# A change to a kernel

A Trainium2 kernel in raw Bass. Each change is traced through the code before it is run; then its result is given, and at the end why.

## The inputs

From the reference program:

~~~python
kernel_name = 'mk_xattn_seq_d2_seqx_r2_eb1a96'
~~~

The reference program's inputs, by name, type and shape:

~~~text
x: float32 [4, 1024, 1024]
ctx_2048: float32 [4, 64, 1024]
mask_Bx1xSxS2_ff0: float32 [4, 1, 1024, 64]
mask_BxS2_bf1: bool [4, 64]
L0_xattn_Wq: float32 [1024, 1024]
L0_xattn_bq: float32 [1024]
L0_xattn_Wk: float32 [1024, 256]
L0_xattn_bk: float32 [256]
L0_xattn_Wv: float32 [1024, 256]
L0_xattn_bv: float32 [256]
L0_xattn_Wo: float32 [1024, 1024]
L0_xattn_bo: float32 [1024]
L0_xattn_gamma: float32 [1024]
L0_xattn_beta: float32 [1024]
L1_xattn_Wq: float32 [1024, 1024]
L1_xattn_Wk: float32 [1024, 1024]
L1_xattn_Wv: float32 [1024, 1024]
L1_xattn_Wo: float32 [1024, 1024]
L1_xattn_ln_gamma: float32 [1024]
L1_xattn_ln_beta: float32 [1024]
L1_xattn_gate: float32 [1]
~~~

## The kernel

This version passes the check below. Parts that the changes do not touch are left out, as marked.

~~~python
from contextlib import ExitStack
import concourse.bass as bass
from concourse import mybir
F32 = mybir.dt.float32
F32R = mybir.dt.float32r
U8 = mybir.dt.uint8
ALU = mybir.AluOpType
ACT = mybir.ActivationFunctionType
AX_X = mybir.AxisListType.X
P = 128
BATCH, SEQ, D = 4, 1024, 1024
KEYS = 64
TOKENS = BATCH * SEQ
KT = D // P
BLK = 512
NBLK = TOKENS // BLK
TPB = BLK // P
NTILE = TOKENS // P
HALF = 512
H0, KVH0 = 32, 8
HD0 = D // H0
GRP = H0 // KVH0
# ... lines 23 to 28 left out
CTX = BATCH * KEYS
def f32(ap):
    return ap.bitcast(F32)
def three(nc, out, a, b, start, stop):
    nc.tensor.matmul(out, a[1], b[0], start=start, stop=False)
    nc.tensor.matmul(out, a[0], b[1], start=False, stop=False)
    return nc.tensor.matmul(out, a[0], b[0], start=False, stop=stop)
# ... lines 36 to 38 left out
UNITS = NBLK * KT
SLOTS = 2 * NTILE
CHUNK = 256
NCHUNK = TOKENS // CHUNK
TAB, LEAD = 6, 4
def after(eng, sem, n):
    if n > 0:
        eng.wait_ge(sem, n)
def program(nc, ps, ident, d, w):
    with ExitStack() as mem:
        def at(name, kb, shape, dt=F32):
            return nc.alloc_sbuf_tensor_at(name, shape, dt, offset=BASE + int(kb * 1024))
        def sem(name):
            return mem.enter_context(nc.semaphore("a_" + name))
# ... lines 53 to 56 left out
        xT = [[at(f"xT{i}{x}", 64 + 32 * i + 16 * j, [P, KT, BLK], F32R) for j, x in enumerate("hl")] for i in range(2)]
        xTr = [at(f"xT{i}r", 80 + 32 * i, [P, KT, BLK]) for i in range(2)]
        xr = [at(f"xr{i}", o, [P, TPB, D // TPB]) for i, o in enumerate((144, 148, 194, 198))]
        ctx = at("ctx", 96, [P, 2, D])
        ctxT = [at(f"ctxT{x}", 104 + 8 * j, [P, KT, CTX], F32R) for j, x in enumerate("hl")]
        wkr, wvr = at("wk0r", 168, [P, KT, KV0]), at("wv0r", 152, [P, KT, KV0])
        wk = [at("wk0h", 176, [P, KT, KV0], F32R), at("wk0l", 168, [P, KT, KV0], F32R)]
        wv = [at("wv0h", 184, [P, KT, KV0], F32R), at("wv0l", 152, [P, KT, KV0], F32R)]
        kst = [at(f"kst{h}", 136 + 2 * h, [P, BATCH, 2, KEYS], F32R) for h in range(2)]
        vst = [at(f"vst{r}", 140 + 2 * r, [P, KVH0, 2, HD0], F32R) for r in range(2)]
        kf, vf = at("kf", 202, [P, 2, CTX]), at("vf", 204, [P, 2, KV0])
        qs = [[at(f"qs{i}{x}", 152 + 4 * i + 2 * j, [P, TPB, P], F32R) for j, x in enumerate("hl")] for i in range(2)]
        kb = [at(f"kb{i}", 160 + 2 * i, [P, GRP, 2, KEYS], F32R) for i in range(2)]
        vb = [at(f"vb{i}", 164 + 2 * i, [P, 2, 2, P], F32R) for i in range(2)]
        pr = [at(f"pr{i}", 168 + 4 * i, [P, GRP, TPB, KEYS]) for i in range(2)]
        pTr = [at(f"pT{i}r", 176 + 8 * i, [P, 2, GRP, P]) for i in range(2)]
        pT = [[at(f"pT{i}h", 180 + 8 * i, [P, 2, GRP, P], F32R), at(f"pT{i}l", 176 + 8 * i, [P, 2, GRP, P], F32R)]
              for i in range(2)]
# ... lines 75 to 78 left out
        oc = [at(f"ocr{i}", o + 8, [P, KT, CHUNK]) for i, o in enumerate((128, 96))]
        oT = [[at(f"oc{i}h", o, [P, KT, CHUNK], F32R), at(f"oc{i}l", o + 8, [P, KT, CHUNK], F32R)]
              for i, o in enumerate((128, 96))]
        xb = [at(f"xb{i}", 144 + 4 * i, [P, D]) for i in range(2)]
        y = [at(f"y{i}", 32 + 4 * i, [P, D]) for i in range(3)]
        gam0, bet0, bo0 = at("gam0", 44, [P, D]), at("bet0", 48, [P, D]), at("bo0", 52, [P, D])
# ... lines 85 to 92 stand in the diff
        bd = [[at(f"bd{i}{x}", 180 + 2 * i + j, [P, BATCH, KEYS], F32R) for j, x in enumerate("hl")]
              for i in range(2)]
        ost = [at(f"ost{i}", 184 + 4 * i, [P, 2, HALF]) for i in range(3)]
        def pieces(name, places):
            hi = [at(f"{name}{c}h", o, [P, 2, HALF], F32R) for c, o in enumerate(places)]
# ... lines 98 to 104 stand in the diff
        xd, x2r = at("xd", 176, [P, TPB, D // TPB]), at("x2r", 192, [P, KT, P])
        x2T = [at(f"x2T{x}", 188 + 4 * j, [P, KT, P], F32R) for j, x in enumerate("hl")]
        prob, pd = at("prob", 128, [P, H1, KEYS]), at("pd", 108, [P, TPB, D // TPB])
        pd0 = at("pd0", 140, [P, TPB, D // TPB])
        probr = [at(f"prob{i}r", o + 4, [P, KT, P]) for i, o in enumerate((144, 96))]
        probT = [[at(f"probT{i}{x}", o + 4 * j, [P, KT, P], F32R) for j, x in enumerate("hl")] for i, o in enumerate((144, 96))]
# ... lines 111 to 114 left out
        bq, bk, bv_row, brow = part(0, KT), part(8, 2), at("bv", 128, [P, KV0]), at("brow", 129, [KT + 2, P])
# ... lines 116 to 123 left out
        Q = [ps[:, HALF * i:HALF * (i + 1)] for i in range(2)]
        S, TR = [ps[:, 1024:2048], ps[:, 2048:3072]], ps[:, 2048:3072]
        V = [ps[:, 3072 + HALF * i:][:, :HALF] for i in range(2)]
        C2 = ps[:, 0:2048]
        O, TT = Q, S[0]
        PJ = [TR[:, HALF * i:][:, :CTX] for i in range(2)]
        X = [V] + [[t[:, HALF * i:HALF * (i + 1)] for i in range(2)] for t in (TT, TR)]
# ... lines 131 to 137 left out
        w_ld, x_ld, k_ld, v_ld, o_st = sems("w_ld", 4), sems("x_ld", 4), sems("k_ld", 2), sems("v_ld", 2), sems("o_st", 2)
# ... lines 139 to 143 left out
        oc_ld, xb_ld, y_st, wt_ld, w1_ld, ost_st = (sems("oc_ld", 2), sems("xb_ld", 2), sems("y_st", 3), sems("wt_ld", 2),
                                                    sems("w1_ld", 2), sems("ost_st", 6))
        n_ld, n_stat, n_aggr, n_coef, n_applied, n_st, n_back, n_turned, n_raw, n_hi, n_lo = (sem(n) for n in (
            "n_ld n_stat n_aggr n_coef n_applied n_st n_back n_turned n_raw n_hi n_lo").split())
        (c1_ld, set_, gated, a_hi, a_loe, a_loo, b_hi, b_loe, b_loo, a_free, b_free, xd_ld, x2_turned, x2_hi, x2_lo,
         keys, k_read, maxed1, centered1, exped1, summed1, recips1, probs1, p1_st, pd_ld, p1_turned, p1_hi, p1_lo, o1_done,
         out_done) = (sem(n) for n in (
# ... lines 151 to 165 stand in the diff
        def wo_groups(u):
            return (u - (UNITS - 7),) if UNITS - 7 <= u <= UNITS else ()
# ... lines 168 to 175 left out
        def table(h):
            return divmod(h - LEAD, TAB) if 0 <= h - LEAD < TAB * KT else (None, None)
# ... lines 178 to 181 left out
        def sync(sp):
# ... lines 183 to 216 left out
            def store_v():
                for r in range(2):
                    sp.wait_ge(v_hi, r + 1)
                    sp.wait_ge(v_lo, r + 1)
                    for h in range(2):
                        sp.dma_start(d["kv"][h, :, :, :, P + 64 * r:P + 64 * (r + 1)].rearrange("b p g c -> (b p) g c"),
                                     f32(vst[r][:, 4 * h:4 * (h + 1)]).rearrange("p g x d -> p g (x d)")).then_inc(vv_st, 16)
# ... lines 224 to 228 left out
            def load_v(u):
                t, g = divmod(u, KT)
                for a in range(4):
                    sp.dma_start(f32(vb[u % 2][32 * a:32 * (a + 1), :, :, 32 * a:32 * (a + 1)]).rearrange("p c x d -> p (c x) d"),
                                 d["kv"][g // 4, t // 2, :, g % 4, P:].rearrange("p (q d) -> p q d", d=HD0))\
# ... lines 234 to 249 stand in the diff
                    sp.wait_ge(o_st[i], 64 * 4 * (t + 1))
                after(sp, o_done, 4 * (c - 1))
                sp.dma_start(oc[c % 2][:], d["o"][t, :, :, CHUNK * a:CHUNK * (a + 1)].rearrange("g p c -> p g c"))\
                    .then_inc(oc_ld[c % 2], 16)
            def load_res(n):
                after(sp, y_done, 2 * (n - 1))
                sp.dma_start(xb[n % 2][:], d["x"][P * n:P * (n + 1), :]).then_inc(xb_ld[n % 2], 16)
# ... lines 257 to 263 stand in the diff
                    sp.wait_ge(n_turned, 2)
                after(sp, outer, 16 * (f - 1) + 8)
# ... lines 266 to 282 left out
            def store_x2(n):
                sp.wait_ge(normed, n + 1)
                sp.dma_start(d["x2"][P * n:P * (n + 1), :], y[n % 3][:]).then_inc(y_st[n % 3], 16)
            def slot(u):
                t, g = divmod(u, KT)
                if u == 64:
                    sp.wait_ge(q_done, UNITS)
                    for dst, name in ((bo0, "bo0"), (gam0, "gamma0"), (bet0, "beta0")):
# ... lines 291 to 307 stand in the diff
                if 4 <= u < UNITS + 4:
                    v = u - 4
                    sp.wait_ge(o_ev, v + 1)
# ... lines 311 to 418 left out
            def layer1(u):
                b, m = divmod(u, KT)
                if u == 0:
# ... lines 422 to 424 left out
                    for c in (2, 4, 5, 6, 7):
# ... lines 426 to 432 stand in the diff
                    for c in range(4):
# ... lines 434 to 468 left out
        def tensor(pe):
            def turn_ctx():
                for k in range(KT):
                    for r in range(2):
                        last = nc.tensor.transpose(C2[:, CTX * k + P * r:][:, :P], ctx[:, r, P * k:P * (k + 1)], ident[:])
                last.then_inc(ctx_t, 1)
            def turn_norm(i):
                pe.wait_ge(s_read, UNITS)
                pe.wait_ge(n_back, 64)
                after(pe, n_raw, i)
# ... lines 479 to 485 stand in the diff
            turn_ctx()
            pe.wait_ge(b_ld, 32)
            nc.tensor.transpose(PJ[0][:, :KT + 2], brow[:], ident[:KT + 2, :KT + 2]).then_inc(b_turned, 1)
            pe.wait_ge(ctx_lo, 4)
            pe.wait_ge(kv_lo, 1)
            for h in range(2):
                for k in range(KT):
# ... lines 493 to 505 stand in the diff
                    if ks[0] == 0:
                        if g == 0:
                            pe.wait_ge(x_lo, 4 * (t + 1))
                        after(pe, q_lo, u - 1)
                    for k in ks:
                        if t == 0 and k == 0:
                            pe.wait_ge(wq_lo, g + 1)
                        last = three(nc, Q[u % 2], [wq[x][:, k, P * g:P * (g + 1)] for x in (0, 1)],
# ... lines 514 to 521 stand in the diff
                    pe.wait_ge(k_ld[v % 2], 16 * GRP * (v // 2 + 1))
                    after(pe, s_read, v - 1)
                    if v == 1:
                        pe.wait_ge(vfull, 2)
                    for m in range(TPB):
                        last = three(nc, S[v % 2][:, 256 * m:256 * (m + 1)], [qs[v % 2][x][:, m] for x in (0, 1)],
                                     [kb[v % 2][:, :, x] for x in (0, 1)], True, True)
                    last.then_inc(scores, 1)
                if u < UNITS:
                    query(range(6, KT))
                else:
# ... lines 533 to 547 stand in the diff
                n, half = divmod(h, 2)
                c, a = divmod(n, 2)
                if h % 4 == 0:
                    pe.wait_ge(oc_lo, 2 * c + 4)
                if h < 2:
                    pe.wait_ge(wo_lo, 4 * (h + 1))
                after(pe, y_done, h - 1)
                for k in range(KT):
                    last = three(nc, O[half], [oT[c % 2][x][:, k, P * a:P * (a + 1)] for x in (0, 1)],
# ... lines 557 to 579 stand in the diff
                else:
                    for r in pairs(s):
                        if r == 0:
                            pe.wait_ge(o_ev, UNITS)
# ... lines 584 to 625 left out
            def output(u):
# ... lines 627 to 631 left out
                for c in range(KT):
# ... lines 633 to 637 left out
                    for k in range(2):
                        last = three(nc, O1[n], [probT[u % 2][x][:, 2 * q + k] for x in (0, 1)],
                                     [B[x][c][:, k] for x in (0, 1)], q == 0 and k == 0, q == 3 and k == 1)
                    if q == 3:
                        last.then_inc(o1_done, 1)
                    elif m == KT - 1:
# ... lines 644 to 649 stand in the diff
            for u in range(2, NTILE):
# ... lines 651 to 654 left out
        def project(pe, f, i):
            pe.wait_ge(n_lo, 2)
            pe.wait_ge(wT_lo, 2 * f + i + 1)
            after(pe, bd_lo, 2 * (f - 1) + i + 1)
            for k in range(KT):
                last = three(nc, PJ[i], [wT[x][:, k] for x in (0, 1)], [normT[x][:, k] for x in (0, 1)], k == 0, k == KT - 1)
            last.then_inc(proj, 1)
        def scalar(act):
            def split_x(n):
                act.wait_ge(x_turned, n + 1)
                t, m = divmod(n, TPB)
                c = slice(P * m, P * (m + 1))
                nc.scalar.copy(xT[t % 2][0][:, :, c], xTr[t % 2][:, :, c]).then_inc(x_hi, 1)
            def split_wq(g):
                c = slice(P * g, P * (g + 1))
                act.wait_ge(w_ld[g // 2], 16)
                nc.scalar.copy(wq[0][:, :, c], wqr[:, :, c]).then_inc(wq_hi, 1)
            def split_wo(g):
                c = slice(P * g, P * (g + 1))
                act.wait_ge(w_ld[g // 2], 32)
                act.wait_ge(q_done, UNITS - KT + g + 1)
                nc.scalar.copy(wo[0][:, :, c], wor[:, :, c]).then_inc(wo_hi, 1)
# ... lines 677 to 695 left out
            act.dma_start(bv_row[:], row(w["bv0"], KV0)).then_inc(bv_ld, 16)
            act.wait_ge(ctx_t, 1)
            for i in range(4):
                nc.scalar.copy(ctxT[0][:, 2 * i:2 * i + 2, :], C2[:, HALF * i:HALF * (i + 1)]).then_inc(ctx_hi, 1)
            act.wait_ge(b_turned, 1)
# ... lines 701 to 739 stand in the diff
                                         bias=bq[:, u % KT:u % KT + 1]).then_inc(q_hi, 1)
# ... lines 741 to 761 left out
            def diagonal(f, i):
                act.wait_ge(proj, 2 * f + i + 1)
                after(act, outer, 16 * (f - 1) + 8 * (i + 1))
                nc.scalar.copy(bd[i][0][:].rearrange("p b (r i) -> p b r i", r=2),
                               PJ[i].rearrange("p (r b i) -> p b r i", r=2, b=BATCH)).then_inc(bd_hi, 1)
            def out_slot(h):
# ... lines 768 to 781 stand in the diff
                    elif s == 2:
                        act.wait_ge(wo1_turned, f + 1)
                        after(act, outer, 16 * f)
                        nc.scalar.copy(woT[0][:], TT).then_inc(wo1_hi, 1)
# ... lines 786 to 805 left out
            def split_ab(which, b, c):
                act.wait_ge(ab_ld[c // 2], 96 * b + 64 * which + 32)
                if which == 0 and c < KT - 1:
                    act.wait_ge(a_free, (KT - 1) * (b - 1) + c + 1)
                elif which == 0:
                    act.wait_ge(keys, KT * b)
                elif b and c % 4 == 3:
                    act.wait_ge(o1_done, 2 * KT * b - 1 + c // 4)
                elif b:
# ... lines 815 to 821 stand in the diff
            def split_x2(u):
                act.wait_ge(x2_turned, u + 1)
                nc.scalar.copy(x2T[0][:], x2r[:]).then_inc(x2_hi, 1)
# ... lines 825 to 848 left out
            for c in range(2):
                split_ab(1, 0, c)
# ... lines 851 to 857 stand in the diff
                if m == KT - 1 and b + 1 < BATCH:
# ... lines 859 to 870 left out
        def vector(dve):
# ... lines 872 to 877 left out
            def split_x(n):
                t, m = divmod(n, TPB)
                c = slice(P * m, P * (m + 1))
                dve.wait_ge(x_hi, n + 1)
                nc.vector.tensor_tensor(xT[t % 2][1][:, :, c], xTr[t % 2][:, :, c], f32(xT[t % 2][0][:, :, c]),
                                        ALU.subtract).then_inc(x_lo, 1)
# ... lines 884 to 888 left out
            def split_wq(g):
                c = slice(P * g, P * (g + 1))
                dve.wait_ge(wq_hi, g + 1)
                nc.vector.tensor_tensor(wq[1][:, :, c], wqr[:, :, c], f32(wq[0][:, :, c]), ALU.subtract).then_inc(wq_lo, 1)
            def split_wo(g):
                c = slice(P * g, P * (g + 1))
                dve.wait_ge(wo_hi, g + 1)
                nc.vector.tensor_tensor(wo[1][:, :, c], wor[:, :, c], f32(wo[0][:, :, c]), ALU.subtract).then_inc(wo_lo, 1)
            def norm_stats(i):
                r, n = divmod(i, 2)
                dve.wait_ge(n_ld, 32 + 64)
                nc.vector.bn_stats(cst[:, r, n], ctxe[:, r, HALF * n:HALF * (n + 1)]).then_inc(n_stat, 1)
            for i in range(4):
                split_ctx(ctxT, i, i + 1)
            dve.wait_ge(kv_hi, 1)
# ... lines 904 to 931 stand in the diff
                if 2 <= u < UNITS + 2:
                    v = u - 2
                    dve.wait_ge(exped, v + 1)
# ... lines 935 to 937 left out
                    after(dve, probs, v)
# ... lines 939 to 946 stand in the diff
                        nc.vector.bn_aggr(cmv[:, r], cst[:, r]).then_inc(n_aggr, 1)
# ... lines 948 to 982 left out
            def diagonal(f, i):
                dve.wait_ge(bd_hi, 2 * f + i + 1)
                nc.vector.tensor_tensor(bd[i][1][:].rearrange("p b (r i) -> p b r i", r=2),
                                        PJ[i].rearrange("p (r b i) -> p b r i", r=2, b=BATCH),
                                        f32(bd[i][0][:]).rearrange("p b (r i) -> p b r i", r=2), ALU.subtract).then_inc(bd_lo, 1)
            def out_slot(h):
# ... lines 989 to 1002 stand in the diff
                        diagonal(f, 1)
# ... lines 1004 to 1015 left out
                if half == 1:
                    dve.wait_ge(st_done, 2 * (n + 1))
# ... lines 1018 to 1023 stand in the diff
                        for i in range(0 if r < 4 else 1, 2):
                            after(dve, *place(f, r, i))
                        if r < 4:
                            nc.vector.tensor_copy(ost[(8 * f + r) % 3][:].rearrange("p e (b h s) -> p e b h s", b=BATCH, h=2)[:, :, :, 1],
# ... lines 1028 to 1033 stand in the diff
                src = Ar[c] if b == 0 and which == 0 else raw[c]
                nc.vector.tensor_tensor(M[1][c][:], src[:], f32(M[0][c][:]), ALU.subtract).then_inc(b_loo if which else a_loo, 1)
# ... lines 1036 to 1054 left out
            def finish(u):
                dve.wait_ge(x_ld[u % 4], 64 * NTILE // 4 + 16 * (u // 4 + 1))
                for n in range(2):
                    dve.wait_ge(o1_done, 2 * u + n + 1)
# ... lines 1059 to 1064 stand in the diff
                nc.vector.transpose(probr[u % 2][:].rearrange("p k (t j) -> p t k j", t=TPB),
                                    (pd if u else pd0)[:].rearrange("p t (i k) -> p t k i", k=KT)).then_inc(p1_turned, 1)
            def prepare(h):
                if h == 16:
# ... lines 1069 to 1072 left out
                    for b in range(BATCH):
# ... lines 1074 to 1079 stand in the diff
                    dve.wait_ge(gated, 1)
            for u in range(UNITS + SLOTS):
# ... lines 1082 to 1087 left out
                if u >= UNITS:
                    out_slot(u - UNITS)
# ... lines 1090 to 1099 stand in the diff
                if m == KT - 1 and b + 1 < BATCH:
# ... lines 1101 to 1110 left out
                if m == 1:
# ... lines 1112 to 1120 stand in the diff
            nc.gpsimd.memset(ident[:], 0.0).then_inc(ones, 1)
# ... lines 1122 to 1127 left out
            for i in range(2):
# ... lines 1129 to 1141 stand in the diff
                pool.wait_ge(n_coef, 1)
# ... lines 1143 to 1175 left out
            def chunk_lo(c, i, size=4):
                part_ = slice(size * i, size * (i + 1))
                pool.wait_ge(oc_hi, (2 * c + 2 if c else 0) + i + 1)
                nc.gpsimd.tensor_tensor(oT[c % 2][1][:, part_], oc[c % 2][:, part_], f32(oT[c % 2][0][:, part_]),
                                        ALU.subtract).then_inc(oc_lo, 1)
# ... lines 1181 to 1195 left out
            def out_slot(h):
# ... lines 1197 to 1212 left out
                later = h % 4 == 1 and 1 < h // 4 + 1 < NCHUNK
                if later and not seam:
                    chunk_lo(h // 4 + 1, 0)
                if half == 1:
# ... lines 1217 to 1225 stand in the diff
                src = Ar[c] if b == 0 and which == 0 else raw[c]
                nc.gpsimd.tensor_tensor(M[1][c][:], src[:], f32(M[0][c][:]), ALU.subtract).then_inc(b_loe if which else a_loe, 1)
# ... lines 1228 to 1230 left out
            def prob_lo(u):
                pool.wait_ge(p1_hi, u + 1)
                nc.gpsimd.tensor_tensor(probT[u % 2][1][:], probr[u % 2][:], f32(probT[u % 2][0][:]), ALU.subtract).then_inc(p1_lo, 1)
# ... lines 1234 to 1244 left out
            for u in range(UNITS + SLOTS):
# ... lines 1246 to 1250 left out
                slot(u)
# ... lines 1252 to 1262 stand in the diff
                    for c in (0, 2, 4):
                        low(0, b + 1, c)
# ... lines 1265 to 1290 left out
def build(nc, i, out):
    d = {
        "o": nc.dram_tensor("o_scratch", [NBLK, KT, P, BLK], F32).ap(),
        "x2": nc.dram_tensor("x2_scratch", [TOKENS, D], F32).ap(),
        "kv": nc.dram_tensor("kv_scratch", [2, BATCH, HD0, GRP, 2 * P], F32).ap(),
        "a": nc.dram_tensor("a_scratch", [BATCH, D, D], F32).ap(),
        "b": nc.dram_tensor("b_scratch", [BATCH // 2, KT, 2, P, D], F32).ap(),
        "x": i["x"].rearrange("b s d -> (b s) d"),
        "ctx": i["ctx_2048"].rearrange("b s d -> (b s) d"),
        "p": nc.dram_tensor("p_scratch", [2, P, D], F32).ap(),
        "norm": nc.dram_tensor("norm_scratch", [CTX, D], F32).ap(),
# ... lines 1302 to 1310 left out
    with ExitStack() as mem:
        ident = mem.enter_context(nc.sbuf_tensor("ident", [P, P], F32))
        ps = mem.enter_context(nc.psum_tensor("ps", [P, 8 * HALF], F32))
# ... lines 1314 to 1333 left out
~~~

## The check

Each version is built for the chip and then run in the instruction-level simulator with its race detector on. The run must end, and the outputs must be finite and agree with the reference within bounds. A version can fail by a data race, a semaphore race, a deadlock, NaN or inf, wrong values, a read of memory that it has not written, or a refusal by the build. The simulator fills memory that was never written with NaN and refuses most reads of bytes that still belong to an earlier tile.

## Change 1, to the kernel above

~~~diff
--- before.py
+++ after.py
@@ -85,8 +85,9 @@
         ctxn, ctxe = at("ctxn", 194, [P, 2, D]), at("ctxe", 128, [P, 2, D])
         normTr = at("normTr", 120, [P, KT, CTX])
         normT = [at(f"normT{x}", 112 + 8 * j, [P, KT, CTX], F32R) for j, x in enumerate("hl")]
-        wt = [at(f"wt{i}", 56 + 4 * i, [P, D]) for i in range(2)]
+        wt = [at(f"wt{i}", 56 + 4 * i, [P, TPB, D // TPB]) for i in range(2)]
         wT = [at(f"wT{x}", 152 + 4 * j, [P, KT, P], F32R) for j, x in enumerate("hl")]
+        wTr = at("wTr", 200, [P, KT, P])
         wq1r, wo1r = at("wq1r", 196, [P, D]), at("wo1r", 168, [P, KT, P])
         wqs = [at("wqsh", 160, [P, KT, P], F32R), at("wqsl", 164, [P, KT, P], F32R)]
         woT = [at(f"woT{x}", 172 + 4 * j, [P, D], F32R) for j, x in enumerate("hl")]
@@ -98,7 +99,7 @@
             lo = [at(f"{name}{c}l", o + 4, [P, 2, HALF], F32R) for c, o in enumerate(places)]
             return [hi, lo]
         A0 = (56, 112, 120, 152, 196, 160, 168, 180)
-        A, B = pieces("A", A0), pieces("B", (0, 8, 16, 24, 64, 32, 40, 48))
+        A, B = pieces("A", A0), pieces("B", (0, 8, 16, 24, 64, 48, 40, 32))
         Ar = [at(f"A{c}r", o + 4, [P, 2, HALF]) for c, o in enumerate(A0)]
         raw = [at(f"raw{c}", o, [P, 2, HALF]) for c, o in enumerate((132, 136, 140, 104, 72, 76, 80, 84))]
         xt = [at(f"xt{i}", 88 + 4 * i, [P, D]) for i in range(2)]
@@ -151,15 +152,16 @@
              "c1_ld set gated a_hi a_loe a_loo b_hi b_loe b_loo a_free b_free xd_ld x2_turned x2_hi x2_lo keys "
              "k_read maxed1 centered1 exped1 summed1 recips1 probs1 p1_st pd_ld p1_turned p1_hi p1_lo o1_done out_done").split())
         ab_ld, stored = sems("ab_ld", 4), sems("stored", 4)
-        B0_DVE, B0_POOL = (1, 2, 3, 5, 7), (0, 4, 6)
         def lo_done(c, b, which):
             if which == 0:
                 if b == 0:
                     return a_loo, c + 1
                 return (a_loo, 4 * b + c // 2 + 5) if c % 2 else (a_loe, 4 * (b - 1) + c // 2 + 1)
             if b == 0:
-                return (b_loo, B0_DVE.index(c) + 1) if c in B0_DVE else (b_loe, B0_POOL.index(c) + 1)
-            return (b_loo, 4 * b + c // 2 + 2) if c % 2 else (b_loe, 4 * b + c // 2)
+                return b_loo, c + 1
+            return (b_loo, 4 * b + c // 2 + 5) if c % 2 else (b_loe, 4 * (b - 1) + c // 2 + 1)
+        def wq_groups(u):
+            return (2, 3) if u == 0 else (u + 3,) if u + 3 < KT else ()
         def next_x(u):
             t, g = divmod(u, KT)
             return 4 * (t + 1) + g // 2 if g % 2 == 0 and t + 1 < NBLK else None
@@ -234,16 +236,12 @@
                         .then_inc(v_ld[u % 2], 16)
             def load_norm():
                 for dst, name in ((gam1, "gamma1"), (bet1, "beta1")):
-                    sp.dma_start(dst, w[name].rearrange("(k p) -> p k", p=P), allow_slow_non_contiguous=True).then_inc(n_ld, 16)
+                    sp.dma_start(dst, w[name].rearrange("(p k) -> p k", k=KT)).then_inc(n_ld, 16)
             sp.wait_ge(zeroed, 4)
             sp.wait_ge(kv_st, 16 * 8)
             load_k(0)
             load_k(1)
-            store_v()
             load_wq(2)
-            sp.wait_ge(vv_st, 16 * 4)
-            load_v(0)
-            load_v(1)
             def load_chunk(c):
                 t, a = divmod(c, BLK // CHUNK)
                 for i in range(2):
@@ -257,7 +255,9 @@
             def load_wt(f):
                 after(sp, wt_turned, 2 * f)
                 for i, name in enumerate(("Wk1", "Wv1")):
-                    sp.dma_start(wt[i][:], w[name][P * f:P * (f + 1), :]).then_inc(wt_ld[i], 16)
+                    for a in range(4):
+                        sp.dma_start(wt[i][32 * a:32 * (a + 1)], w[name][P * f:P * (f + 1), 256 * a:256 * (a + 1)]
+                                     .rearrange("(t j) c -> j t c", t=TPB)).then_inc(wt_ld[i], 16)
             def load_w1(f):
                 if f == 0:
                     sp.wait_ge(pv, UNITS)
@@ -291,17 +291,22 @@
                         sp.dma_start(dst[:], row(w[name], D)).then_inc(c_ld, 16)
                     load_chunk(1)
                     load_wt(0)
+                if u == 1:
+                    store_v()
                 if 1 <= u and u + 1 < UNITS:
                     sp.wait_ge(scores, u)
                     load_k(u + 1)
                 if u == 1:
                     load_wq(3)
+                    sp.wait_ge(vv_st, 16 * 4)
+                    load_v(0)
+                    load_v(1)
                 if u < UNITS and (u == 1 or u and u % 2 == 0) and (n := 6 + u // 2) < NTILE:
                     sp.wait_ge(x_turned, n - 3)
                     load_x(sp, n)
-                if 3 <= u <= UNITS:
-                    sp.wait_ge(pv, u - 2)
-                    load_v(u - 1)
+                if 4 <= u <= UNITS + 1:
+                    sp.wait_ge(pv, u - 3)
+                    load_v(u - 2)
                 if g == 2 and t + 1 < NBLK:
                     after(sp, s_read, 8 * t)
                     load_mask(t + 1)
@@ -426,7 +431,6 @@
                         load_raw(1, 0, c)
                     for v in range(2):
                         load_xt(v)
-                    store_x2(NTILE - 1)
                 if 1 <= u and u + 2 < NTILE:
                     load_xd(u + 2)
                 if u and m == 0:
@@ -479,7 +483,7 @@
                 for k in range(4):
                     for r in range(2):
                         last = nc.tensor.transpose(TT[:, CTX * k + P * r:][:, :P],
-                                                   ctxn[:, r, HALF * i + P * k:HALF * i + P * (k + 1)], ident[:])
+                                                   ctxn[:, r].rearrange("p (c e) -> p c e", e=KT)[:, :, 4 * i + k], ident[:])
                 last.then_inc(n_turned, 1)
             pe.wait_ge(ones, 2)
             pe.wait_ge(ctx_ld, 64)
@@ -493,13 +497,14 @@
                     last = three(nc, V[h][:, :CTX], [wk[x][:, k, P * h:P * (h + 1)] for x in (0, 1)],
                                  [ctxT[x][:, k] for x in (0, 1)], k == 0, k == KT - 1)
                 last.then_inc(k_done, 1)
-            pe.wait_ge(kv_lo, 2)
-            pe.wait_ge(b_done, 1)
-            for r in range(2):
-                for k in range(KT):
-                    last = three(nc, PJ[r], [ctxT[x][:, k, P * r:P * (r + 1)] for x in (0, 1)],
-                                 [wv[x][:, k] for x in (0, 1)], k == 0, k == KT - 1)
-                last.then_inc(v_done, 1)
+            def values():
+                pe.wait_ge(kv_lo, 2)
+                pe.wait_ge(b_done, 1)
+                for r in range(2):
+                    for k in range(KT):
+                        last = three(nc, PJ[r], [ctxT[x][:, k, P * r:P * (r + 1)] for x in (0, 1)],
+                                     [wv[x][:, k] for x in (0, 1)], k == 0, k == KT - 1)
+                    last.then_inc(v_done, 1)
             def slot(u):
                 t, g = divmod(u, KT)
                 def query(ks):
@@ -514,8 +519,20 @@
                                      [xT[t % 2][x][:, k] for x in (0, 1)], k == 0, k == KT - 1)
                     if ks[-1] == KT - 1:
                         last.then_inc(q_done, 1)
+                def values_of(v):
+                    pe.wait_ge(p_lo, v + 1)
+                    pe.wait_ge(v_ld[v % 2], 16 * 4 * (v // 2 + 1))
+                    after(pe, o_ev, v - 1)
+                    for c in range(2):
+                        last = three(nc, V[v % 2], [vb[v % 2][:, c, x] for x in (0, 1)], [pT[v % 2][x][:, c].rearrange("p j n -> p (j n)") for x in (0, 1)],
+                                     c == 0, c == 1)
+                    last.then_inc(pv, 1)
                 if u < UNITS:
-                    query(range(0, 6))
+                    query(range(0, 4))
+                if 4 <= u < UNITS + 4:
+                    values_of(u - 4)
+                if u < UNITS:
+                    query(range(4, 6))
                 if 1 <= u <= UNITS:
                     v = u - 1
                     pe.wait_ge(q_lo, v + 1)
@@ -533,15 +550,6 @@
                     if u >= UNITS + SLOTS - 2:
                         logits(u - (UNITS + SLOTS - 2))
                     half_tile(u - UNITS)
-                if 3 <= u < UNITS + 3:
-                    v = u - 3
-                    pe.wait_ge(p_lo, v + 1)
-                    pe.wait_ge(v_ld[v % 2], 16 * 4 * (v // 2 + 1))
-                    after(pe, o_ev, v - 1)
-                    for c in range(2):
-                        last = three(nc, V[v % 2], [vb[v % 2][:, c, x] for x in (0, 1)], [pT[v % 2][x][:, c].rearrange("p j n -> p (j n)") for x in (0, 1)],
-                                     c == 0, c == 1)
-                    last.then_inc(pv, 1)
                 if 1 <= u - UNITS < 3:
                     turn_norm(u - UNITS - 1)
             def half_tile(h):
@@ -557,23 +565,15 @@
                                  [wo[x][:, k, HALF * half:HALF * (half + 1)] for x in (0, 1)], k == 0, k == KT - 1)
                 last.then_inc(o_done, 1)
             def table_part(f, s):
-                if s in (0, 1):
-                    if s == 1:
-                        project(pe, f, 0)
-                    pe.wait_ge(wt_ld[s], 16 * (f + 1))
-                    if s == 0:
-                        if f == 0:
-                            pe.wait_ge(n_raw, 2)
-                        after(pe, evac_a, 8 * f)
-                        after(pe, evac_d, 8 * f)
-                    else:
-                        pe.wait_ge(wT_lo, 2 * f + 1)
-                    for k in range(KT):
-                        last = nc.tensor.transpose(TT[:, P * k:P * (k + 1)], wt[s][:, P * k:P * (k + 1)], ident[:])
-                    last.then_inc(wt_turned, 1)
+                if s == 0:
+                    return
+                if s == 1:
+                    project(pe, f, 0)
                 elif s == 2:
                     project(pe, f, 1)
                     pe.wait_ge(w1_ld[1], 16 * (f + 1))
+                    after(pe, evac_a, 8 * f)
+                    after(pe, evac_d, 8 * f)
                     for k in range(KT):
                         last = nc.tensor.transpose(TT[:, P * k:P * (k + 1)], wo1r[:, k, :], ident[:])
                     last.then_inc(wo1_turned, 1)
@@ -644,6 +644,8 @@
                         last.then_inc(b_free, 1)
             for u in range(UNITS + SLOTS):
                 slot(u)
+                if u == 0:
+                    values()
                 f, s = table(u - UNITS)
                 if f is not None:
                     table_part(f, s)
@@ -701,39 +703,43 @@
             nc.scalar.copy(small[:, :KT + 2], PJ[0][:, :KT + 2]).then_inc(b_done, 1)
             act.wait_ge(kv_ld0, 16)
             nc.scalar.copy(wk[0][:], wkr[:]).then_inc(kv_hi, 1)
-            act.wait_ge(kv_ld1, 16)
-            nc.scalar.copy(wv[0][:], wvr[:]).then_inc(kv_hi, 1)
             for n in range(4):
                 split_x(n)
             split_wq(0)
+            act.wait_ge(kv_ld1, 16)
+            nc.scalar.copy(wv[0][:], wvr[:]).then_inc(kv_hi, 1)
+            split_wq(1)
             for h in range(2):
                 act.wait_ge(kfull, h + 1)
                 nc.scalar.copy(kst[h][:, :, 0, :].rearrange("p b (r i) -> p b r i", r=2),
                                kf[:, h].rearrange("p (r b i) -> p b r i", r=2, b=BATCH)).then_inc(k_hi, 1)
-            split_wq(1)
-            for r in range(2):
-                act.wait_ge(vfull, r + 1)
-                nc.scalar.copy(vst[r][:, :, 0, :], vf[:, r].rearrange("p (g d) -> p g d", g=KVH0)).then_inc(v_hi, 1)
             act.wait_ge(b_done, 1)
+            def values():
+                for r in range(2):
+                    act.wait_ge(vfull, r + 1)
+                    nc.scalar.copy(vst[r][:, :, 0, :], vf[:, r].rearrange("p (g d) -> p g d", g=KVH0)).then_inc(v_hi, 1)
             def slot(u):
+                if 2 <= u < UNITS + 2:
+                    v = u - 2
+                    act.wait_ge(centered, v + 1)
+                    e = pr[v % 2][:].rearrange("p j m s -> p (j m s)")
+                    nc.scalar.activation(e, e, ACT.Exp).then_inc(exped, 1)
+                if u < UNITS:
+                    for g in wq_groups(u):
+                        split_wq(g)
+                    if (n := next_x(u)) is not None:
+                        split_x(n)
+                    if u == 1:
+                        values()
+                    for g in wo_groups(u):
+                        split_wo(g)
                 if 4 <= u < UNITS + 4:
                     v = u - 4
                     act.wait_ge(pv, v + 1)
                     after(act, o_st[v % 2], 64 * (v // 2))
                     nc.scalar.copy(ot[v % 2][:].rearrange("p (j i m) -> p j i m", j=GRP, m=TPB),
                                    V[v % 2].rearrange("p (j m i) -> p j i m", j=GRP, m=TPB)).then_inc(o_ev, 1)
-                if 2 <= u < UNITS + 2:
-                    v = u - 2
-                    act.wait_ge(centered, v + 1)
-                    e = pr[v % 2][:].rearrange("p j m s -> p (j m s)")
-                    nc.scalar.activation(e, e, ACT.Exp).then_inc(exped, 1)
                 if u < UNITS:
-                    if u + 2 < KT:
-                        split_wq(u + 2)
-                    if (n := next_x(u)) is not None:
-                        split_x(n)
-                    for g in wo_groups(u):
-                        split_wo(g)
                     act.wait_ge(q_done, u + 1)
                     after(act, scores, u - 1)
                     nc.scalar.activation(qs[u % 2][0][:], Q[u % 2].rearrange("p (n m) -> p m n", m=TPB), ACT.Identity,
@@ -768,14 +774,20 @@
                 n, half = divmod(h, 2)
                 if h == LEAD:
                     act.wait_ge(pv, UNITS)
+                def split_wt(f, i):
+                    act.wait_ge(wt_turned, 2 * f + i + 1)
+                    after(act, proj, 2 * f + i)
+                    nc.scalar.copy(wT[0][:], wTr[:]).then_inc(wT_hi, 1)
+                f, s = table(h)
+                if f and s == 0:
+                    split_wt(f, 0)
                 f, s = table(h - 1)
                 if f is not None:
                     if s in (0, 1):
                         if s == 1:
                             diagonal(f, 0)
-                        act.wait_ge(wt_turned, 2 * f + s + 1)
-                        after(act, proj, 2 * f + s)
-                        nc.scalar.copy(wT[0][:], TT).then_inc(wT_hi, 1)
+                        if s == 1 or f == 0:
+                            split_wt(f, s)
                         if s == 0:
                             act.wait_ge(w1_ld[0], 16 * (f + 1))
                             nc.scalar.copy(wqs[0][:], wq1r[:].rearrange("p (q e) -> p e q", e=KT)).then_inc(w1_hi, 1)
@@ -815,7 +827,11 @@
                     act.wait_ge(b_free, 6 * (b - 1) + c - c // 4 + 1)
                 if which and b == 0:
                     act.wait_ge(o_done, SLOTS)
-                    if c >= 5:
+                    if c in (5, 6):
+                        act.wait_ge(normed, NTILE)
+                    if c == 6:
+                        act.wait_ge(y_st[2], 16 * len(range(2, NTILE, 3)))
+                    if c == 7:
                         for i in range(3):
                             act.wait_ge(y_st[i], 16 * len(range(i, NTILE, 3)))
                 nc.scalar.copy((B if which else A)[0][c][:], raw[c][:]).then_inc(b_hi if which else a_hi, 1)
@@ -851,7 +867,11 @@
             exponential(1)
             affine(NTILE - 1)
             prob_hi(0)
-            for c in range(2, KT):
+            for c in range(2, 4):
+                split_ab(1, 0, c)
+            act.wait_ge(normed, NTILE)
+            act.dma_start(d["x2"][P * (NTILE - 1):, :], y[(NTILE - 1) % 3][:]).then_inc(y_st[(NTILE - 1) % 3], 16)
+            for c in range(4, KT):
                 split_ab(1, 0, c)
             for u in range(2, NTILE):
                 b, m = divmod(u, KT)
@@ -904,28 +924,29 @@
             nc.vector.tensor_tensor(wk[1][:], wkr[:], f32(wk[0][:]), ALU.subtract).then_inc(kv_lo, 1)
             for n in range(4):
                 turn_x(n)
+            split_x(2)
+            split_x(3)
+            split_wq(0)
             dve.wait_ge(b_done, 1)
             for h in range(2):
                 dve.wait_ge(k_done, h + 1)
                 nc.vector.tensor_scalar(kf[:, h], V[h][:, :CTX], bk[:, h:h + 1], SCALE0, ALU.add, ALU.mult).then_inc(kfull, 1)
-            split_x(2)
-            split_x(3)
-            split_wq(0)
+            split_wq(1)
             for h in range(2):
                 dve.wait_ge(k_hi, h + 1)
                 nc.vector.tensor_tensor(kst[h][:, :, 1, :].rearrange("p b (r i) -> p b r i", r=2),
                                         kf[:, h].rearrange("p (r b i) -> p b r i", r=2, b=BATCH),
                                         f32(kst[h][:, :, 0, :]).rearrange("p b (r i) -> p b r i", r=2), ALU.subtract)\
                     .then_inc(k_lo, 1)
-            dve.wait_ge(bv_ld, 16)
-            for r in range(2):
-                dve.wait_ge(v_done, r + 1)
-                nc.vector.tensor_tensor(vf[:, r], PJ[r], bv_row[:], ALU.add).then_inc(vfull, 1)
-            split_wq(1)
-            for r in range(2):
-                dve.wait_ge(v_hi, r + 1)
-                nc.vector.tensor_tensor(vst[r][:, :, 1, :], vf[:, r].rearrange("p (g d) -> p g d", g=KVH0),
-                                        f32(vst[r][:, :, 0, :]), ALU.subtract).then_inc(v_lo, 1)
+            def values():
+                dve.wait_ge(bv_ld, 16)
+                for r in range(2):
+                    dve.wait_ge(v_done, r + 1)
+                    nc.vector.tensor_tensor(vf[:, r], PJ[r], bv_row[:], ALU.add).then_inc(vfull, 1)
+                for r in range(2):
+                    dve.wait_ge(v_hi, r + 1)
+                    nc.vector.tensor_tensor(vst[r][:, :, 1, :], vf[:, r].rearrange("p (g d) -> p g d", g=KVH0),
+                                            f32(vst[r][:, :, 0, :]), ALU.subtract).then_inc(v_lo, 1)
             def slot(u):
                 if 1 <= u <= UNITS and (n := next_x(u - 1)) is not None:
                     split_x(n)
@@ -939,8 +960,10 @@
                     nc.vector.reciprocal(rs, sm).then_inc(recips, 1)
                 if u < UNITS and (n := next_x(u)) is not None:
                     turn_x(n)
-                if u + 2 < KT:
-                    split_wq(u + 2)
+                for g in wq_groups(u):
+                    split_wq(g)
+                if u == 1:
+                    values()
                 if u == 2 * KT - 2:
                     dve.wait_ge(n_stat, 4)
                     for r in range(2):
@@ -989,14 +1012,21 @@
                 n, half = divmod(h, 2)
                 if h == 0:
                     dve.wait_ge(c_ld, 48)
+                def split_wt(f, i):
+                    dve.wait_ge(wT_hi, 2 * f + i + 1)
+                    nc.vector.tensor_tensor(wT[1][:], wTr[:], f32(wT[0][:]), ALU.subtract).then_inc(wT_lo, 1)
+                f, s = table(h)
+                if f and s == 0:
+                    split_wt(f, 0)
                 f, s = table(h - 1)
                 if f is not None:
                     if s in (0, 1):
                         if s == 1:
                             diagonal(f, 0)
-                        dve.wait_ge(wT_hi, 2 * f + s + 1)
-                        nc.vector.tensor_tensor(wT[1][:], TT.rearrange("p (k c) -> p k c", k=KT), f32(wT[0][:]),
-                                                ALU.subtract).then_inc(wT_lo, 1)
+                        if s == 1 or f == 0:
+                            split_wt(f, s)
+                        if s == 0 and f == 0:
+                            turn_wt(0, 1)
                     elif s == 2:
                         dve.wait_ge(wo1_hi, f + 1)
                         nc.vector.tensor_tensor(woT[1][:], TT, f32(woT[0][:]), ALU.subtract).then_inc(wo1_lo, 1)
@@ -1018,6 +1048,12 @@
                     after(dve, coef, 4 * n)
                     nc.vector.bn_aggr(mv, st).then_inc(aggr, 1)
                 f, s = table(h)
+                if h == LEAD:
+                    turn_wt(0, 0)
+                if f and s == 0:
+                    turn_wt(f, 1)
+                if s == 4 and f + 1 < KT:
+                    turn_wt(f + 1, 0)
                 if f is not None and s >= 3:
                     for r in pairs(s):
                         dve.wait_ge(outer, 16 * f + 2 * r + 2)
@@ -1028,6 +1064,14 @@
                                                   X[r % 3][1].rearrange("p (e b s) -> p e b s", e=2, b=BATCH)).then_inc(evac_d, 1)
                         else:
                             nc.vector.tensor_copy(ost[(8 * f + r) % 3][:, 1], X[r % 3][1]).then_inc(evac_d, 1)
+            def turn_wt(f, i):
+                if f == 0 and i == 0:
+                    dve.wait_ge(n_turned, 2)
+                    dve.wait_ge(o_st[0], 64 * UNITS // 2)
+                dve.wait_ge(wt_ld[i], 64 * (f + 1))
+                after(dve, wT_lo, 2 * f + i)
+                nc.vector.transpose(wTr[:].rearrange("p k (t j) -> p t k j", t=TPB),
+                                    wt[i][:].rearrange("p t (i k) -> p t k i", k=KT)).then_inc(wt_turned, 1)
             def low(which, b, c):
                 dve.wait_ge(b_hi if which else a_hi, KT * b + c + 1)
                 M = B if which else A
@@ -1059,6 +1103,9 @@
                     cols = slice(HALF * n, HALF * (n + 1))
                     nc.vector.scalar_tensor_tensor(out=xt[u % 2][:, cols], in0=O1[n], scalar=gt, in1=xt[u % 2][:, cols],
                                                    op0=ALU.mult, op1=ALU.add).then_inc(out_done, 1)
+            def prob_lo(u):
+                dve.wait_ge(p1_hi, u + 1)
+                nc.vector.tensor_tensor(probT[u % 2][1][:], probr[u % 2][:], f32(probT[u % 2][0][:]), ALU.subtract).then_inc(p1_lo, 1)
             def turn_prob(u):
                 dve.wait_ge(pd_ld, 64 * (u + 1))
                 after(dve, o1_done, 2 * (u - 1))
@@ -1074,6 +1121,11 @@
                         nc.vector.copy_predicated(bias[:, b], km[:, b], zero[:]).then_inc(set_, 1)
                 if 0 <= (c := h - (LEAD + TAB * KT + 2)) < KT:
                     low(0, 0, c)
+                if h > LEAD + TAB * KT and h % 4 == 1 and (c := h // 4 + 1) < NCHUNK:
+                    for i in range(2):
+                        dve.wait_ge(oc_hi, 2 * c + 2 + i + 1)
+                        nc.vector.tensor_tensor(oT[c % 2][1][:, 4 * i:4 * i + 4], oc[c % 2][:, 4 * i:4 * i + 4],
+                                                f32(oT[c % 2][0][:, 4 * i:4 * i + 4]), ALU.subtract).then_inc(oc_lo, 1)
                 if h == SLOTS - 5:
                     turn_x2(0)
                     dve.wait_ge(set_, 2 + BATCH)
@@ -1090,10 +1142,11 @@
                     prepare(u - UNITS)
             turn_prob(0)
             total(1)
+            prob_lo(0)
             gamma(NTILE - 1)
             dve.wait_ge(scaled, NTILE)
             nc.vector.tensor_tensor(y[(NTILE - 1) % 3][:], y[(NTILE - 1) % 3][:], bet0[:], ALU.add).then_inc(normed, 1)
-            for c in B0_DVE:
+            for c in range(KT):
                 low(1, 0, c)
             for u in range(2, NTILE):
                 b, m = divmod(u, KT)
@@ -1112,9 +1165,7 @@
                     for c in range(1, KT, 2):
                         low(1, b, c)
             turn_prob(NTILE - 1)
-            dve.wait_ge(p1_hi, NTILE)
-            nc.vector.tensor_tensor(probT[(NTILE - 1) % 2][1][:], probr[(NTILE - 1) % 2][:],
-                                    f32(probT[(NTILE - 1) % 2][0][:]), ALU.subtract).then_inc(p1_lo, 1)
+            prob_lo(NTILE - 1)
             finish(NTILE - 2)
             finish(NTILE - 1)
         def gpsimd(pool):
@@ -1129,13 +1180,13 @@
                 nc.gpsimd.memset(f32(kb[i][:]), 0.0).then_inc(zeroed, 1)
                 nc.gpsimd.memset(f32(vb[i][:]), 0.0).then_inc(zeroed, 1)
             pool.wait_ge(ones, 5)
-            pool.wait_ge(kv_hi, 2)
-            pool.wait_ge(kv_lo, 1)
-            nc.gpsimd.tensor_tensor(wv[1][:], wvr[:], f32(wv[0][:]), ALU.subtract).then_inc(kv_lo, 1)
             for n in range(2):
                 c = slice(P * n, P * (n + 1))
                 pool.wait_ge(x_hi, n + 1)
                 nc.gpsimd.tensor_tensor(xT[0][1][:, :, c], xTr[0][:, :, c], f32(xT[0][0][:, :, c]), ALU.subtract).then_inc(x_lo, 1)
+            pool.wait_ge(kv_hi, 2)
+            pool.wait_ge(wq_lo, 1)
+            nc.gpsimd.tensor_tensor(wv[1][:], wvr[:], f32(wv[0][:]), ALU.subtract).then_inc(kv_lo, 1)
             def norm_coefficients():
                 pool.wait_ge(n_aggr, 2)
                 nc.gpsimd.tensor_scalar(crstd, cmv[:, :, 1], EPS1, None, ALU.add).then_inc(n_coef, 1)
@@ -1217,9 +1268,8 @@
                     coefficients(n)
                 if seam and half == 1 and n + 1 < NTILE:
                     residual(n + 1)
-                if later:
-                    for i in range(0 if seam else 1, 2):
-                        chunk_lo(h // 4 + 1, i)
+                if later and not seam:
+                    chunk_lo(h // 4 + 1, 1)
             def low(which, b, c):
                 pool.wait_ge(b_hi if which else a_hi, KT * b + c + 1)
                 M = B if which else A
@@ -1252,11 +1302,7 @@
                 if u >= UNITS:
                     out_slot(u - UNITS)
                     prepare(u - UNITS)
-            low(1, 0, 0)
-            prob_lo(0)
             scale(1)
-            for c in B0_POOL[1:]:
-                low(1, 0, c)
             for u in range(2, NTILE):
                 b, m = divmod(u, KT)
                 if m == KT - 1 and b + 1 < BATCH:
~~~

### Trace

1. Hunks in order.
- wt is reshaped to [P,4,256]; wTr is new at 200 KB.
- B5 and B7 swap places (48 and 32).
- lo_done is rewritten for b_loo/b_loe; wq_groups is new.
- gam1/bet1 load by "(p k)". store_v and load_v(0/1) move to sp slot 1, and later load_v moves a slot.
- load_wt makes four DMAs per weight. store_x2(31) leaves sp and goes to scalar.
- turn_norm takes strided columns. The V projection moves into values(): tensor runs it after slot 0, scalar and vector in slot 1.
- The pv matmuls move earlier in slots from u=4.
- table_part loses its weight transposes; vector's turn_wt into wTr replaces them, with split_wt on scalar and vector.
- Chunks 14 and 15 of oc_lo, prob_lo(0) and all of low(1,0,c) move to vector. Pool's wv split now waits `wq_lo` 1.

2. Does the new weight layout agree with the norm layout? The load gives wt[32a+j, t, c] = w[128f+32t+j, 256a+c]. The 32x32 blocks of `nc.vector.transpose` give wTr[32a+i, k, 32t+j] = w[32t+j, 256a+8i+k], so feature 8p+k sits on partition p. turn_norm takes `[:, :, 4 * i + k]` of "(c e)", feature 8c+k, and gamma uses "(p k)". All three match. wt_ld gains 64 per f, and turn_wt waits `64 * (f + 1)`.

3. wTr at 200..204: who held those bytes? ctxn (194..202) is closed by `n_turned` 2. xr3 and kf are long finished. The wait `o_st[0], 64 * UNITS // 2` is 2048, all 32 stores of that parity; ot's place is left out. Ar[4] is also 200..204, but its A chunk needs columns from f=7, so a load of valid a_scratch data follows wT_lo 16 through proj, bd_lo and outer.

4. Table protocol, f=0: vector runs turn_wt(0,0) at h=4, split_wt(0,0) at h=5, then turn_wt(0,1), which waits wT_lo 1, already issued. f=3: turn_wt(3,0) runs at s=4 of f=2, split at h=22, turn_wt(3,1) later in h=22 on wT_lo 7. f=7: `f + 1 < KT` stops further turns. Counts agree. The sp line that issues load_wt(f+1) is left out.

5. project(f,0) formerly followed the evac waits that s=0 made. Can it now overwrite X[2] in TR early? It waits `wT_lo, 2 * f + 1`. That increment follows vector's evacuations at s=3..5 on a FIFO queue, and it follows wT_hi on scalar. Scalar's evacuation lines are left out; if they stand in the same slots as vector's, the order carries.

6. lo_done: B for b=0 is b_loo 1..8. For b=1, c=1 gives 4+0+5=9, and c=0 gives b_loe 1. Both match the queues.
B5 covers bet0/bo0, B6 y2/gam0, B7 y0/y1. c=5 and 6 wait normed 32, c=6 also y_st[2] 160, c=7 all y_st. Tile 31 is y1 and its scalar store increments y_st[1]. These close.

7. oc_lo from two engines: vector's chunk 14 at h=53 follows st_done 54, hence o_done 54. Tensor passed `oc_lo` 30 at h=52 before that, so chunk 13's counts cannot be confused with these. p1_lo 1 comes from vector ahead of turn_prob(1) on the same queue, which feeds pool's prob_lo(1). Ordered.

8. values() and PSUM: PJ lies in S[1]. The scores of v=1 wait `vfull, 2`, and slot 0 uses only Q[0]. Closed.

9. values() and SBUF: which buffers does it read, and who overwrites them? KV0 = 8*32 = 256, so wv[1] ("wv0l") is 8*256*4 = 8 KB at 152..160. qs[0] occupies 152..156: qs0h 152..154 and qs0l 154..156. Formerly tensor issued the V projection before any query, so q_done 1 implied that wv had been read. Now slot(0) issues query and increments q_done, and only afterwards values() reads `wv[x][:, k]`.

10. Scalar's write in slot 0 is `act.wait_ge(q_done, u + 1)`, then `after(act, scores, u - 1)` (no wait at u=0), then the activation into `qs[u % 2][0]`. This needs q_done 1 only. wv[1] k=0 and k=1 lie in exactly those 2 KB, and the r=1 group reads them after 24 matmuls of r=0. Pool's write of wv[1] is waited for by tensor only in values(), by `kv_lo` 2, after q_done 1, so it is not ordered before the qs write by q_done either. Nothing in that chain names v_done.

11. Could something earlier in scalar's slot 0 close it? It runs split_wq(2), split_wq(3) (w_ld[1]) and split_x(4) (`x_turned` 5). Scalar's values(), which waits vfull, is at u=1. So only vector's turn_x(4) could carry v_done. Vector formerly waited v_done 2 before slot(0) in program order; now its wait is in values() at u=1, after turn_x(4) at u=0. turn_x's body is left out, and no printed line shows a v_done wait there.

12. The same removal exposes a second pair. xTr[1] is 16 KB at 112..128 and ctxT's low half is 112..120. turn_x(4) in vector slot 0 writes the former while values() reads `ctxT[1]`. split_x(4) writes xT[1] high at 96..112 over ctxT high at 104..112. The former program-order guard is gone here too. Engines run independently, as the Trainium skill's architecture page states, so only semaphores order them.

13. Other moves: pT[1] (184..192) over wv high is written in slots that follow the scores of v=1, so after vfull 2. load_v(0) follows vv_st 64. The pv shift is consistent: load_v(u-2) waits pv u-3. These close.

14. Forecast: the V projection was moved behind the first query while its operands' bytes are reused on q_done 1 and in turn_x(4). On the printed lines, scalar's qs[0] write and tensor's wv[1] read are unordered, on every schedule, so the race detector should stop it. The remaining doubt is a v_done wait inside the omitted turn_x, which would close both pairs, scalar's writes through x_turned 5.

Verdict before the run: it fails with a data race (chance of passing: 36 in 100).

### Result

The version failed with a data race.

~~~text
RaceCondition: Single-core race (core 0)
READ(ctxTl_64) without proper synchronization with prior op WRITE(xT1r_57) which is DVE instruction #18, but this READ is only synchronized with DVE instructions through #12.
Prior Instruction I-13945 : DVE StreamTranspose wait:S[a_x_ld0]>=128 out=[dt.float32@xT1r_57_set:[[4096, 128], [32, 4], [512, 8], [1, 32]]] in=[dt.float32@xr0_58_set:[[1024, 128], [256, 4], [1, 8], [8, 32]]]  update:S[a_x_turned]++1
Current Instruction I-2862 :  PE Matmult wait:S[a_b_done]>=1 out=[dt.float32@ps_set+2048:[[4096, 128], [1, 256]]] in=[dt.float32r@wv0h_69_set:[[2048, 128], [1, 256]], dt.float32r@ctxTl_64_set:[[2048, 128], [1, 128]]] start_tensor_calc=True stop_tensor_calc=False tile_size=(128, 128) tile_position=(0, 0) 
~~~

## Trying a fix

Step 12 found it: `xT1r`, write 18, is `turn_x(4)`, unordered with `values()` reading `ctxTl`; DVE synchronization reaches only 12. Waiting `v_done` 2 before `turn_x(4)` restores the guard. `x_turned` 5 carries it through `split_x(4)` to the `qs[0]` write of steps 9 to 11.

~~~diff
--- before.py
+++ after.py
@@ -959,4 +959,6 @@
                     after(dve, probs, v)
                     nc.vector.reciprocal(rs, sm).then_inc(recips, 1)
+                if u == 0:
+                    dve.wait_ge(v_done, 2)
                 if u < UNITS and (n := next_x(u)) is not None:
                     turn_x(n)
~~~

Both v_done increments follow every read of ctxT and wv, so the xT[1] and qs[0] writes now follow them. No cycle shows: slot 0 on tensor and `values()` need wq_lo 1, x_lo 4, kv_lo 2 and b_done, all produced before vector's new wait or by pool before its slots. The remaining doubt is a second fault later in this large change, in left-out lines around the table slots or the seam. Chance of passing: 80 in 100.

The patched version passed the check.

The run confirms that ordering `turn_x(4)` after `v_done` 2 lets the version pass; it was not run on a chip. In the forecast, "Both v_done increments follow every read" is false: the first precedes the r=1 reads, and the wait for 2 covers them. The patch cures the fault and keeps the projection behind the first query. It gives up the overlap of `turn_x(4)` with that projection, and holds back vector's `split_wq(2)` and `split_wq(3)`, which could be issued ahead of the new wait.

## Why change 1 failed

The rule that decides the case comes from the code and the message: a write over another engine's operand needs a semaphore path from that operand's last read. Before the change, vector's two v_done waits stood ahead of its `slot(0)`, and program order carried them to `turn_x(4)`. A chip could be harmed too: the architecture page that step 12 cites calls unsynchronised access to the same memory by two engines a real hazard, and here V could be computed from transposed x.

The trace in hindsight. The root cause was reached: step 11 finds that vector's v_done wait now follows `turn_x(4)`, and step 12 names the reported pair. Both hold.

Step 11 left a doubt over the left-out body of `turn_x`. The message settles it, since the transpose ran before the first V matmul, which a hidden wait for v_done 2 would have prevented. The single wait printed on the transpose would not settle it alone: the matmul's line shows only `a_b_done`, though the code also waits `kv_lo` 2 before it.

The pair put first, scalar's `qs[0]` write against tensor's `wv[1]` read, is not in the message and was not run alone. In the patched version it is ordered as well, since scalar waits x_turned 5 in `split_x(4)` before that write.

Step 5 leaned on scalar's left-out evacuation lines and step 3 on the left-out place of ot. The patch touches neither, and the patched version passed with both parts of the change in place.

To carry over. When a matmul group and its completion waits are moved later past a slot, list each buffer the group reads and check that every engine's next writer of those bytes still follows the group's last read of them, through its completion semaphore or a signal ordered after it.
